# A change to a kernel

A Trainium2 kernel in raw Bass. Each change is traced through the code before it is run; then its result is given, and at the end why.

## The inputs

From the reference program:

~~~python
kernel_name = 'mk_xattn_seq_d1_seqx_r4_1e6724'
~~~

The reference program's inputs, by name, type and shape:

~~~text
x: float32 [4, 1024, 256]
ctx_1024: float32 [4, 77, 256]
mask_BxSxS2_ik1: int32 [4, 1024, 77]
L0_xattn_W_Q: float32 [256, 256]
L0_xattn_W_K: float32 [256, 256]
L0_xattn_W_V: float32 [256, 256]
L0_xattn_W_O: float32 [256, 256]
L0_xattn_gamma: float32 [256]
L0_xattn_beta: float32 [256]
~~~

## The kernel

This version passes the check below. Parts that the changes do not touch are left out, as marked.

~~~python
from contextlib import ExitStack
import concourse.bass as bass
from concourse import mybir
F32 = mybir.dt.float32
F16 = mybir.dt.float16
I32 = mybir.dt.int32
ALU = mybir.AluOpType
ACT = mybir.ActivationFunctionType
AX = mybir.AxisListType
P = 128
BATCH = 4
SEQ = 1024
D = 256
HEADS = 16
DK = D // HEADS
KEYS = 77
EPS = 1e-5
BLOCK = 512
BLOCKS = BATCH * SEQ // BLOCK
PER_BATCH = BLOCKS // BATCH
TILES = BLOCK // P
HALVES = D // P
PER_HALF = HEADS // HALVES
PAIRS = HEADS // 2
STEPS = PAIRS
QUADS = HEADS // 4
CHUNKS = BLOCK // 32
Q_ROW = KEYS
# ... lines 29 to 31 left out
KSCALE = 1.0 / float(DK) ** 0.5
GROUPS = [(0, 6), (6, 12), (12, 16)]
UNITS = len(GROUPS) * TILES
# ... lines 35 to 43 stand in the diff
WARM_UP = 40
Y_RING = 4
R_RING = 3
# ... lines 47 to 65 stand in the diff
    with stack:
        def sb(name, shape, dt=F32):
            return stack.enter_context(nc.sbuf_tensor(name, shape, dt))
        def ps(name, shape, dt=F32):
            return stack.enter_context(nc.psum_tensor(name, shape, dt))
        def sem(name):
            return stack.enter_context(nc.semaphore(name))
        x_t = [sb(f"x_t{i}", [P, HALVES, BLOCK]) for i in range(X_RING)]
        mask_i = [sb(f"mask_i{i}", [KEYS, BLOCK], I32) for i in range(2)]
        wq_t, wk_t, wv_t, wo_t = (sb(f"w{c}_t", [P, HALVES, D]) for c in "qkvo")
        ctx_t = sb("ctx_t", [P, HALVES, BATCH * KEYS])
        gamma_sb = sb("gamma_sb", [P, D])
        beta_sb = sb("beta_sb", [P, D])
        ident16 = sb("ident16", [P, P], F16)
        ones16 = sb("ones16", [KEYS, P], F16)
        zeros16 = sb("zeros16", [P, P], F16)
        minus_half = sb("minus_half", [P, TILES])
        all_keys = sb("all_keys", [P, 1])
        k16 = sb("k16", [P, 2, HALVES, BATCH * KEYS], F16)
        kb_flat = sb("kb", [ROWS, HEADS * BATCH * KEYS], F16)
        kb_rows = kb_flat[:, :].rearrange("p (h c) -> p h c", h=HEADS)
        kb = kb_flat[:, :].rearrange("p (h b k) -> p h b k", h=HEADS, b=BATCH)
        v_all = sb("v_all", [KEYS, BATCH, HEADS, 32])
        eq16 = [sb(f"eq16_{i}", [KEYS, BLOCK], F16) for i in range(2)]
        not_full = [sb(f"not_full{i}", [P, BLOCK], F16) for i in range(2)]
        mask_t = [sb(f"mask_t{i}", [KEYS, BLOCK], F16) for i in range(2)]
        q32 = sb("q32", [P, HALVES, BLOCK])
        q16 = sb("q16", [P, HALVES, 2, BLOCK], F16)
        R = [sb(f"R{i}", [ROWS, HEADS, BLOCK], F16) for i in range(R_RING)]
        neg_max = sb("neg_max", [P, TILES, HEADS], F16)
        neg_max_t = sb("neg_max_t", [HEADS, BLOCK], F16)
        first_max_all = sb("first_max", [P, len(GROUPS), TILES, HEADS], F16)
        first_max = [first_max_all[:, g, :, :] for g in range(len(GROUPS))]
        first_max_t = [sb(f"first_max_t{g}", [HEADS, BLOCK], F16) for g in range(len(GROUPS))]
        probs = sb("probs", [KEYS, PAIRS, 2, BLOCK])
# ... lines 101 to 103 left out
        ctx_e = [sb(f"ctx_e{i}", [P, HALVES, BLOCK]) for i in range(2)]
        y = [sb(f"y{i}", [P, TILES, D]) for i in range(Y_RING)]
        bn = sb("bn", [P, TILES, 6])
        mean_var = sb("mean_var", [P, TILES, 2])
        var_eps = sb("var_eps", [P, TILES])
        neg_mean = sb("neg_mean", [P, TILES])
        rstd = sb("rstd", [P, TILES])
        shift = sb("shift", [P, TILES])
        bn_last = sb("bn_last", [P, TILES, 6])
        mean_var_last = sb("mean_var_last", [P, TILES, 2])
        var_eps_last = sb("var_eps_last", [P, TILES])
        rstd_last = sb("rstd_last", [P, TILES])
        warm_sb = sb("warm_sb", [P, 2])
        scores_ps = [ps(f"scores_ps{i}", [P, 2, BLOCK]) for i in range(2)]
        max_ps = [ps(f"max_ps{i}", [P, BLOCK]) for i in range(2)]
# ... lines 119 to 128 stand in the diff
        s_x = [sem(f"s_x{i}") for i in range(Y_RING)]
        s_y = [sem(f"s_y{i}") for i in range(Y_RING)]
# ... lines 131 to 137 stand in the diff
        s_R = [[sem(f"s_R{i}_{e}") for e in range(HALVES)] for i in range(R_RING)]
        max_done, max_reduced = sem("max_done"), sem("max_reduced")
        first_mask, warm = sem("first_mask"), sem("warm")
        first_zero, first_done, first_ready = sem("first_zero"), sem("first_done"), sem("first_ready")
        s_first = [sem(f"s_first{g}") for g in range(len(GROUPS))]
        nm_done, nm_ready, s_nm = sem("nm_done"), sem("nm_ready"), sem("s_nm")
        scores_done, exp_done = sem("scores_done"), sem("exp_done")
        pv_done, pv_turned = sem("pv_done"), sem("pv_turned")
        rden_ready, ctx_normed, ctx_e_ready = sem("rden_ready"), sem("ctx_normed"), sem("ctx_e_ready")
        out_done, out_ready = sem("out_done"), sem("out_ready")
        bn_ready, mv_ready = sem("bn_ready"), sem("mv_ready")
        ve_ready, rstd_ready, shift_ready = sem("ve_ready"), sem("rstd_ready"), sem("shift_ready")
        y_normed, y_gamma, y_beta = sem("y_normed"), sem("y_gamma"), sem("y_beta")
        last_added, last_scaled, last_shifted = sem("last_added"), sem("last_scaled"), sem("last_shifted")
        last_bn, last_mv, last_ve, last_rstd = sem("last_bn"), sem("last_mv"), sem("last_ve"), sem("last_rstd")
        PARTS = 3
        def q_rows(of, part, lo, hi):
            return of[Q_ROW + part:MAX_ROW:PARTS, lo:hi, :]
        x_rows = x.rearrange("b (m p t) d -> p (b m) t d", p=P, t=TILES)
        out_rows = out.rearrange("b (m p t) d -> p (b m) t d", p=P, t=TILES)
        block = stack.enter_context(nc.Block())
        N = BLOCKS
        @block.sync
        def _(sp):
            def load_xt(m):
                if m >= X_RING:
                    sp.wait_ge(q_done, HALVES * (m - X_RING + 1))
                sp.dma_start(x_t[m % X_RING][:, :, :], x_cols[m, :, :].rearrange("p (t q) -> p t q", t=HALVES)
                             ).then_inc(s_xt[m % X_RING], 16)
            def load_mask_i(m):
                if m >= 2:
                    sp.wait_ge(eq_ready, m - 1)
                sp.dma_start(mask_i[m % 2][:, :], mask_cols[m, :, :]).then_inc(s_mask[m % 2], 16)
            def load_x(m):
                if m >= Y_RING:
                    sp.wait_ge(s_y[m % Y_RING], 16 * (m // Y_RING))
                sp.dma_start(y[m % Y_RING][:, :, :], x_rows[:, m, :, :]).then_inc(s_x[m % Y_RING], 16)
            def free_R(m, e):
                if m >= R_RING:
                    sp.wait_ge(scores_done, PAIRS * (m - R_RING) + (e + 1) * PAIRS // HALVES)
            def load_mask(m, e):
                lo, hi = e * PER_HALF, (e + 1) * PER_HALF
                sp.wait_ge(mask_ready, m + 1)
                free_R(m, e)
                sp.dma_start(R[m % R_RING][0:KEYS, lo:hi, :],
                             mask_t[m % 2][:, :].unsqueeze(1).to_broadcast([KEYS, PER_HALF, BLOCK])
                             ).then_inc(s_R[m % R_RING][e], 16)
            def load_q(m, e):
                lo, hi = e * PER_HALF, (e + 1) * PER_HALF
                free_R(m, e)
                sp.wait_ge(q_high, HALVES * m + e + 1)
                for part in (0, 2):
# ... lines 190 to 202 stand in the diff
            load_mask_i(0)
            sp.dma_start(wk_t[:, :, :], w_k).then_inc(s_wk, 16)
            load_xt(0)
            load_mask_i(1)
            load_xt(1)
# ... lines 208 to 227 stand in the diff
            for n in range(N):
                if 1 <= n and n + 2 < N:
                    load_mask(n + 2, 1)
                    load_q(n + 2, 1)
                if n + 4 < N:
# ... lines 233 to 235 left out
                if n + 3 < N:
# ... lines 237 to 240 left out
            store_y(N - 3)
            store_y(N - 2)
            for half in range(2):
                sp.wait_ge(last_shifted, half + 1)
                sp.dma_start(out_rows[:, N - 1, 2 * half:2 * half + 2, :], y[(N - 1) % Y_RING][:, 2 * half:2 * half + 2, :]
                             ).then_inc(s_y[(N - 1) % Y_RING], 16)
            for i in range(Y_RING):
                uses = (N - 1 - i) // Y_RING + 1
                sp.wait_ge(s_y[i], 16 * (uses + (i == (N - 1) % Y_RING)))
        @block.gpsimd
        def _(pool):
            def eq(m):
                pool.wait_ge(s_mask[m % 2], 16 * (m // 2 + 1))
                pool.wait_ge(count_done, m - 1)
                pool.wait_ge(mask_ready, m - 1)
                nc.gpsimd.tensor_scalar(eq16[m % 2][:, :], mask_i[m % 2][:, :], 1.0, BIG, ALU.is_equal, ALU.mult
# ... lines 257 to 263 stand in the diff
                                        ).then_inc(mask_ready, 1)
            def q_lo(m, e):
                pool.wait_ge(q_high, HALVES * m + e + 1)
                nc.gpsimd.tensor_tensor(q16[:, e, 1, :], q32[:, e, :], q16[:, e, 0, :], ALU.subtract).then_inc(q_low, 1)
            def norm(m, t):
                v, u = t // 2, t % 2
                pool.wait_ge(rden_ready, QUADS * m + t + 1)
                if m > 0:
                    pool.wait_ge(ctx_e_ready, HALVES * (m - 1) + v + 1)
                nc.gpsimd.tensor_tensor(ctx_n[:, v, :, u * DK:(u + 1) * DK], ctx_q[:, t % 2, :, 0:DK],
                                        rden[:, t % 2, :].unsqueeze(2).to_broadcast([P, CHUNKS, DK]),
                                        ALU.mult).then_inc(ctx_normed, 1)
            def moments(m):
                pool.wait_ge(mv_ready, TILES * (m + 1))
# ... lines 278 to 280 left out
                nc.gpsimd.tensor_scalar(neg_mean[:, :], mean_var[:, :, 0], -1.0, None, ALU.mult).then_inc(ve_ready, 1)
# ... lines 282 to 284 left out
                nc.gpsimd.tensor_tensor(shift[:, :], rstd[:, :], neg_mean[:, :], ALU.mult).then_inc(shift_ready, 1)
            def times_gamma(m, half):
                rows = y[m % Y_RING][:, 2 * half:2 * half + 2, :]
# ... lines 288 to 290 left out
                nc.gpsimd.tensor_tensor(rows, rows, gamma_sb[:, :].unsqueeze(1).to_broadcast([P, 2, D]),
                                        ALU.mult).then_inc(y_gamma, 1)
            def plus_beta(m, half):
                rows = y[m % Y_RING][:, 2 * half:2 * half + 2, :]
                pool.wait_ge(y_gamma, 2 * m + half + 1)
                nc.gpsimd.tensor_tensor(rows, rows, beta_sb[:, :].unsqueeze(1).to_broadcast([P, 2, D]),
                                        ALU.add).then_inc(y_beta, 1)
            pool.memset(ones16[:, :], 1.0).then_inc(consts, 1)
            pool.memset(all_keys[:, :], KEYS * BIG).then_inc(consts, 1)
            pool.memset(zeros16[:, :], 0.0).then_inc(consts, 1)
            pool.wait_ge(consts, 3)
            pool.affine_select(out=ident16[:, :], in_=zeros16[:, :], compare_op=ALU.not_equal, fill=1.0,
# ... lines 303 to 306 left out
            pool.memset(v_all[:, :, :, DK:DK + 1], 1.0).then_inc(v_zero, 1)
            pool.wait_ge(v_zero, 2)
            pool.memset(first_max_all[:, :, :, :], 0.0).then_inc(first_zero, 1)
# ... lines 310 to 322 stand in the diff
                    mask_product(n + 3)
                if n >= 3:
                    plus_beta(n - 3, 0)
                if n + 3 < N:
                    q_lo(n + 3, 0)
                norm(n, 0)
                if n >= 3:
                    plus_beta(n - 3, 1)
                if n + 3 < N:
                    q_lo(n + 3, 1)
                if n >= 2:
                    moments(n - 2)
                norm(n, 1)
                if n + 4 < N:
                    eq(n + 4)
                norm(n, 2)
                if n >= 2:
                    times_gamma(n - 2, 0)
            times_gamma(N - 3, 1)
            norm(N - 1, 3)
            moments(N - 2)
            for half in range(2):
                plus_beta(N - 3, half)
            for half in range(2):
                times_gamma(N - 2, half)
            for half in range(2):
                two = slice(2 * half, 2 * half + 2)
                pool.wait_ge(last_ve, half + 1)
                nc.gpsimd.tensor_tensor(rstd_last[:, two], var_eps_last[:, two], minus_half[:, two], ALU.pow).then_inc(last_rstd, 1)
# ... lines 352 to 372 stand in the diff
                nc.scalar.activation(v_all[:, 2 * i:2 * i + 2, :, 0:DK],
                                     (pv_ps, work_ps)[i][0:KEYS, :].rearrange("k (b h d) -> k b h d", b=2, d=DK),
                                     ACT.Copy).then_inc(v_ready, 1)
# ... lines 376 to 382 stand in the diff
                act.wait_ge(nm_done, m)
                if m > 1:
                    act.wait_ge(s_nm, 16 * (m - 1))
                nc.scalar.activation(neg_max_t[:, :], max16[0:HEADS, 0:BLOCK], ACT.Copy).then_inc(nm_ready, 1)
# ... lines 387 to 390 left out
            def exp(n, s):
# ... lines 392 to 394 left out
                nc.scalar.activation(probs[:, s, :, :], scores_ps[s % 2][0:KEYS, :, :], ACT.Exp).then_inc(exp_done, 1)
            def apply(m, t):
                if t == 0:
                    act.wait_ge(shift_ready, m + 1)
                done = nc.scalar.activation(y[m % Y_RING][:, t, :], y[m % Y_RING][:, t, :], ACT.Identity,
                                            bias=shift[:, t:t + 1], scale=rstd[:, t:t + 1])
                if t % 2 == 1:
                    done.then_inc(y_normed, 1)
            act.dma_start(ctx_t[:, :, :], ctx_cols).then_inc(s_ctx, 16)
            act.dma_start(wq_t[:, :, :], w_q).then_inc(s_wq, 16)
# ... lines 405 to 438 stand in the diff
                            apply(n - 2, t)
            for t in range(TILES):
                apply(N - 2, t)
        @block.vector
# ... lines 443 to 463 stand in the diff
                if m > 0:
                    dve.wait_ge(q_low, HALVES * (m - 1) + e + 1)
                nc.vector.tensor_tensor(q32[:, e, :], bank, not_full[m % 2][:, :], ALU.mult).then_inc(q_scaled, 1)
            def reduce_max(m, u):
                g, t = u // TILES, u % TILES
                lo, hi = GROUPS[g]
                dve.wait_ge(max_done, UNITS * m + u + 1)
                if m == 0 and u == 0:
                    dve.wait_ge(first_zero, 1)
                if u == 0 and m > 1:
                    dve.wait_ge(nm_done, m - 1)
                to = neg_max if m > 0 else first_max[g]
                nc.vector.tensor_reduce(to[:, t, lo:hi],
                                        max_ps[u % 2][:, 0:(hi - lo) * KEYS].rearrange("p (h k) -> p h k", k=KEYS),
                                        AX.X, ALU.max, negate=True).then_inc(max_reduced, 1)
            def turn(m, t):
# ... lines 480 to 482 left out
                nc.vector.transpose(ctx_q[:, t % 2, :, :], pv_ps[:, :]).then_inc(pv_turned, 1)
# ... lines 484 to 490 left out
            def residual(m, half):
                rows = y[m % Y_RING][:, 2 * half:2 * half + 2, :]
                dve.wait_ge(out_done, 2 * m + half + 1)
                dve.wait_ge(s_x[m % Y_RING], 16 * (m // Y_RING + 1))
                nc.vector.tensor_tensor(rows, work_ps[:, :].rearrange("p (t d) -> p t d", d=D), rows, ALU.add
                                        ).then_inc(out_ready, 1)
            def stats(m, half):
                dve.wait_ge(out_ready, 2 * m + half + 1)
                for t in (2 * half, 2 * half + 1):
                    nc.vector.bn_stats(bn[:, t, :], y[m % Y_RING][:, t, :]).then_inc(bn_ready, 1)
                if half == 0 and m > 0:
                    dve.wait_ge(ve_ready, 2 * m)
# ... lines 503 to 511 stand in the diff
                nc.vector.tensor_copy(R[0][0:KEYS, e * PER_HALF:(e + 1) * PER_HALF, :],
                                      mask_t[0][:, :].unsqueeze(1).to_broadcast([KEYS, PER_HALF, BLOCK])).then_inc(first_mask, 1)
# ... lines 514 to 549 stand in the diff
                    if s in (4, 6) and last:
                        residual(n - 1, s // 2 - 2)
                    for m, u in before:
                        reduce_max(m, u)
# ... lines 554 to 561 left out
                    if s in (5, 6) and last:
# ... lines 563 to 565 left out
                    for m, u in behind:
                        reduce_max(m, u)
            turn(N - 1, 3)
            turn_back(N - 1, 1)
            m, rows = N - 1, y[(N - 1) % Y_RING]
            dve.wait_ge(s_x[m % Y_RING], 16 * (m // Y_RING + 1))
            for half in range(2):
                two = slice(2 * half, 2 * half + 2)
                for t in (2 * half, 2 * half + 1):
                    dve.wait_ge(out_done, 2 * m + t + 1)
                    nc.vector.tensor_tensor(rows[:, t, :], last_ps[t], rows[:, t, :], ALU.add).then_inc(last_added, 1)
                for t in (2 * half, 2 * half + 1):
                    dve.wait_ge(last_added, t + 1)
                    nc.vector.bn_stats(bn_last[:, t, :], rows[:, t, :]).then_inc(last_bn, 1)
# ... lines 580 to 584 left out
            for t in range(TILES):
                nc.vector.scalar_tensor_tensor(out=rows[:, t, :], in0=rows[:, t, :], scalar=mean_var_last[:, t, 0:1],
                                               in1=gamma_sb[:, :], op0=ALU.subtract, op1=ALU.mult).then_inc(last_scaled, 1)
            for half in range(2):
                dve.wait_ge(last_rstd, half + 1)
                for t in (2 * half, 2 * half + 1):
                    dve.wait_ge(last_scaled, t + 1)
                    done = nc.vector.scalar_tensor_tensor(out=rows[:, t, :], in0=rows[:, t, :], scalar=rstd_last[:, t:t + 1],
                                                          in1=beta_sb[:, :], op0=ALU.mult, op1=ALU.add)
# ... lines 594 to 614 stand in the diff
                    last = nc.tensor.matmul(bank, wq_t[:, t, e * P:(e + 1) * P], x_t[m % X_RING][:, t, :],
                                            start=(t == 0), stop=(t == HALVES - 1))
                last.then_inc(q_done, 1)
            def max_unit(m, u):
                g, t = u // TILES, u % TILES
                lo, hi = GROUPS[g]
                if t == 0:
                    if m == 0:
# ... lines 623 to 628 stand in the diff
                    pe.wait_ge(nm_ready, m - 1)
                for h in range(lo, hi):
                    last = nc.tensor.matmul(max_ps[u % 2][:, (h - lo) * KEYS:(h - lo + 1) * KEYS],
                                            R[m % R_RING][0:MAX_ROW, h, t * P:(t + 1) * P], kb[0:MAX_ROW, h, m // PER_BATCH, :],
                                            start=True, stop=True)
                last.then_inc(max_done, 1)
# ... lines 635 to 641 stand in the diff
                for t in range(TILES):
                    last = nc.tensor.transpose(max16[0:HEADS, t * P:(t + 1) * P], neg_max[:, t, :], ident16[:, :])
                last.then_inc(nm_done, 1)
            def scores(n, s):
# ... lines 646 to 649 left out
                elif s == 0:
# ... lines 651 to 653 left out
                for i in range(2):
                    last = nc.tensor.matmul(scores_ps[s % 2][0:KEYS, i, :], kb[:, 2 * s + i, n // PER_BATCH, :],
                                            R[n % R_RING][:, 2 * s + i, :], start=True, stop=True)
                last.then_inc(scores_done, 1)
            def values(n, t):
# ... lines 659 to 661 left out
                for j in range(4):
                    last = nc.tensor.matmul(pv_ps[32 * j:32 * (j + 1), :], v_all[:, n // PER_BATCH, 4 * t + j, :],
                                            probs[:, 2 * t + j // 2, j % 2, :], start=True, stop=True)
                last.then_inc(pv_done, 1)
            def project_out(n, half):
                if half == 0:
                    pe.wait_ge(ctx_e_ready, HALVES * (n + 1))
                for i in range(2):
                    q0 = (2 * half + i) * P
                    for v in range(HALVES):
                        last = nc.tensor.matmul(work_ps[:, i * D:(i + 1) * D], ctx_e[n % 2][:, v, q0:q0 + P], wo_t[:, v, :],
                                                start=(v == 0), stop=(v == HALVES - 1))
                last.then_inc(out_done, 1)
            pe.wait_ge(consts, 3)
# ... lines 676 to 743 stand in the diff
                        if s == 3:
                            pe.wait_ge(q_scaled, HALVES * (n + 3) + 1)
# ... lines 746 to 751 stand in the diff
                                pe.wait_ge(out_ready, 2 * (n - 1))
                            project_out(n - 1, 0)
                        if s == 7:
                            pe.wait_ge(out_ready, 2 * (n - 1) + 1)
                            project_out(n - 1, 1)
                    if last_block and s in (3, 5):
# ... lines 758 to 764 stand in the diff
            n = N - 1
            values(n, 3)
            pe.wait_ge(exp_done, PAIRS * N)
            for v in range(HALVES):
                pe.wait_ge(ctx_e_ready, HALVES * n + v + 1)
                for t in range(TILES):
                    last = nc.tensor.matmul(last_ps[t], ctx_e[n % 2][:, v, t * P:(t + 1) * P], wo_t[:, v, :],
                                            start=(v == 0), stop=(v == HALVES - 1))
                    if v == 1:
                        last.then_inc(out_done, 1)
def kernel(**inputs):
# ... lines 776 to 784 left out
    by_d = np.arange(D).reshape(HALVES, PER_HALF, DK).transpose(0, 2, 1).reshape(-1)
    stacked = np.arange(D).reshape(HALVES, 2, 4, DK).transpose(0, 2, 1, 3).reshape(-1)
    laid = {
        "x": x,
        "x_cols": x.reshape(BLOCKS, P, TILES, HALVES, P).transpose(0, 4, 3, 2, 1).reshape(BLOCKS, P, HALVES * BLOCK),
# ... lines 790 to 807 left out
~~~

## The check

Each version is built for the chip and then run in the instruction-level simulator with its race detector on. The run must end, and the outputs must be finite and agree with the reference within bounds. A version can fail by a data race, a semaphore race, a deadlock, NaN or inf, wrong values, a read of memory that it has not written, or a refusal by the build. The simulator fills memory that was never written with NaN and refuses most reads of bytes that still belong to an earlier tile. The race detector takes semaphore waits and drains, with what follows from them, as order. Queue order serves between TensorE's matmuls and transposes, except in the row-tile case below; on another engine it does not order a compute instruction's write after an earlier compute instruction's read, whatever the distance. It also counts as data races, when nothing orders them, two engines on one PSUM bank and 32-partition quadrant, reads included; two matmuls from different row tiles of one tiling mode into one bank and quadrant; and two Pool instructions in which different Q7 cores both read or both write the same 16 partitions, the cores being counted from each operand's start partition. A wait on an engine's compute instruction covers its earlier compute instructions. Most reads of SBUF or PSUM bytes last written under another tensor's name are refused, padding included.

## Change 1, to the kernel above

~~~diff
--- before.py
+++ after.py
@@ -35,9 +35,14 @@
 HALVES_OF_GROUP = [(0,), (0, 1), (1,)]
 UNITS_EARLY = [0, 0, 0, 0, 0, 2, 2, 2]
 UNITS_LATE = [1, 2, 2, 1, 0, 0, 0, 0]
-UNITS_FIRST = [3, 3, 3, 3, 0, 0, 0, 0]
 EARLY = sum(UNITS_EARLY)
 NM_AT = 4
+OWN_FIRST = [2, 2, 0, 0, 0, 0, 0, 0]
+NEXT_FIRST = [0, 0, 3, 3, 3, 3, 0, 0]
+EARLY_FIRST = [0, 0, 0, 0, 0, 0, 2, 2]
+UNITS_SECOND = [2, 2, 2, 2, 0, 0, 0, 0]
+NM_FIRST = 5
+PAIR_KEYS = 2 * KEYS
 LOADS_R = 4
 FIRST_LOADS_R = 3
 X_RING = 2
@@ -47,19 +52,24 @@
 def loaded_R(m):
     loads = LOADS_R * (m // R_RING + 1)
     return 16 * (loads - LOADS_R + FIRST_LOADS_R if m % R_RING == 0 else loads)
+def nm_at(n):
+    return NM_FIRST if n == 0 else NM_AT
 def units_of_step(n, s):
-    if s <= NM_AT:
-        each, first = (UNITS_FIRST, 0) if n == 0 else (UNITS_LATE, EARLY)
-        m = n + 1
+    if n == 0:
+        rows = [(0, UNITS - sum(OWN_FIRST), OWN_FIRST), (1, 0, NEXT_FIRST), (2, 0, EARLY_FIRST)]
+    elif n == 1:
+        rows = [(2, sum(EARLY_FIRST), UNITS_SECOND), (3, 0, UNITS_EARLY)]
     else:
-        each, first, m = UNITS_EARLY, 0, n + 2
-    if m >= BLOCKS:
-        return []
-    u = first + sum(each[:s])
-    return [(m, u + i) for i in range(each[s])]
+        rows = [(n + 1, EARLY, UNITS_LATE), (n + 2, 0, UNITS_EARLY)]
+    return [(m, first + sum(each[:s]) + i) for m, first, each in rows if m < BLOCKS for i in range(each[s])]
 def split_units(n, s):
     units = units_of_step(n, s)
-    before = 0 if s == NM_AT + 1 else max(len(units) - 1, 1)
+    if s == nm_at(n) + 1:
+        before = 0
+    elif s == nm_at(n):
+        before = len(units)
+    else:
+        before = max(len(units) - 1, 1)
     return units[:before], units[before:]
 def cross_attention(nc, x, x_cols, ctx_cols, mask_cols, w_q, w_k, w_v, w_o, gamma, beta, out):
     stack = ExitStack()
@@ -119,10 +129,10 @@
         pv_ps = ps("pv_ps", [P, BLOCK])
         work_ps = ps("work_ps", [P, BLOCK])
         max16 = max_ps[0][:, :].bitcast(F16)
-        pv16, work16 = pv_ps[:, :].bitcast(F16), work_ps[:, :].bitcast(F16)
-        first_max_ps = [pv16, work16, work16]
-        count_ps = [work_ps, work_ps, pv_ps]
-        q_ps = [[scores_ps[m][:, e, :] for e in range(HALVES)] for m in (0, 1, 0)]
+        pv16 = pv_ps[:, :].bitcast(F16)
+        k_ps = [max_ps[0][:, 0:PAIR_KEYS], max_ps[1][:, 0:PAIR_KEYS],
+                work_ps[:, 0:PAIR_KEYS], work_ps[:, PAIR_KEYS:2 * PAIR_KEYS]]
+        q_ps = [[scores_ps[m][:, e, :] for e in range(HALVES)] for m in (0, 1)]
         last_ps = [max_ps[0][:, 0:D], max_ps[1][:, 0:D], scores_ps[0][:, 0, 0:D], scores_ps[0][:, 1, 0:D]]
         s_wq, s_wk, s_wv, s_wo, s_ctx, s_gb = (sem(f"s_{c}") for c in ("wq", "wk", "wv", "wo", "ctx", "gb"))
         s_xt = [sem(f"s_xt{i}") for i in range(X_RING)]
@@ -131,7 +141,7 @@
         s_mask = [sem(f"s_mask{i}") for i in range(2)]
         consts, tail_ones, tail_mask = sem("consts"), sem("tail_ones"), sem("tail_mask")
         k_done, k_high, k_low = sem("k_done"), sem("k_high"), sem("k_low")
-        s_kb = [sem(f"s_kb{e}") for e in range(HALVES)]
+        s_kb = [[sem(f"s_kb{p}_{e}") for e in range(HALVES)] for p in range(2)]
         v_zero, v_done, v_ready = sem("v_zero"), sem("v_done"), sem("v_ready")
         eq_ready, count_done, nf_ready, mask_ready = sem("eq_ready"), sem("count_done"), sem("nf_ready"), sem("mask_ready")
         q_done, q_scaled, q_high, q_low = sem("q_done"), sem("q_scaled"), sem("q_high"), sem("q_low")
@@ -190,13 +200,14 @@
                     sp.dma_start(q_rows(R[m % R_RING], part, lo, hi), q16[:, e, 0, :]).then_inc(s_R[m % R_RING][e], 16)
                 sp.wait_ge(q_low, HALVES * m + e + 1)
                 sp.dma_start(q_rows(R[m % R_RING], 1, lo, hi), q16[:, e, 1, :]).then_inc(s_R[m % R_RING][e], 16)
-            def load_k(e):
+            def load_k(p, e):
                 lo, hi = e * PER_HALF, (e + 1) * PER_HALF
-                sp.wait_ge(k_high, e + 1)
+                pair = slice(p * PAIR_KEYS, (p + 1) * PAIR_KEYS)
+                sp.wait_ge(k_high, HALVES * p + e + 1)
                 for part in (0, 1):
-                    sp.dma_start(q_rows(kb_rows, part, lo, hi), k16[:, 0, e, :]).then_inc(s_kb[e], 16)
-                sp.wait_ge(k_low, e + 1)
-                sp.dma_start(q_rows(kb_rows, 2, lo, hi), k16[:, 1, e, :]).then_inc(s_kb[e], 16)
+                    sp.dma_start(q_rows(kb_rows, part, lo, hi)[:, :, pair], k16[:, 0, e, pair]).then_inc(s_kb[p][e], 16)
+                sp.wait_ge(k_low, HALVES * p + e + 1)
+                sp.dma_start(q_rows(kb_rows, 2, lo, hi)[:, :, pair], k16[:, 1, e, pair]).then_inc(s_kb[p][e], 16)
             def store_y(m):
                 sp.wait_ge(y_beta, 2 * (m + 1))
                 sp.dma_start(out_rows[:, m, :, :], y[m % Y_RING][:, :, :]).then_inc(s_y[m % Y_RING], 16)
@@ -208,20 +219,23 @@
             sp.wait_ge(consts, 1)
             sp.dma_start(kb_flat[MAX_ROW:ROWS, :].rearrange("p (n k) -> p n k", k=KEYS),
                          ones16[0:1, 0:KEYS].unsqueeze(1).to_broadcast([1, HEADS * BATCH, KEYS])).then_inc(tail_ones, 16)
-            load_k(0)
+            load_k(0, 0)
+            load_k(0, 1)
             load_q(0, 0)
-            load_k(1)
             load_q(0, 1)
             load_mask_i(2)
             load_mask(1, 0)
             load_mask(1, 1)
             load_xt(2)
             load_q(1, 0)
+            load_k(1, 0)
+            load_k(1, 1)
             load_q(1, 1)
             load_mask_i(3)
             load_xt(3)
             for e in range(HALVES):
                 load_mask(2, e)
+            for e in range(HALVES):
                 load_q(2, e)
             for w, to in ((gamma, gamma_sb), (beta, beta_sb)):
                 sp.dma_start(to[:, :], w.rearrange("(a d) -> a d", a=1).to_broadcast([P, D])).then_inc(s_gb, 16)
@@ -257,7 +271,9 @@
                                         ).then_inc(eq_ready, 1)
             def mask_product(m):
                 pool.wait_ge(nf_ready, m + 1)
-                if m > 2:
+                if m == 2:
+                    pool.wait_ge(first_mask, HALVES)
+                else:
                     for e in range(HALVES):
                         pool.wait_ge(s_R[(m - 2) % R_RING][e], loaded_R(m - 2))
                 nc.gpsimd.tensor_tensor(mask_t[m % 2][:, :], eq16[m % 2][:, :], not_full[m % 2][0:KEYS, :], ALU.mult
@@ -310,13 +326,22 @@
             pool.wait_ge(first_zero, 1)
             pool.memset(minus_half[:, :], -0.5).then_inc(consts, 1)
             pool.wait_ge(consts, 5)
-            for m in range(3):
-                for e in range(HALVES):
-                    q_lo(m, e)
+            q_lo(1, 0)
+            eq(2)
+            q_lo(1, 1)
+            mask_product(2)
             eq(3)
-            for n in range(N):
-                if n >= 1:
-                    norm(n - 1, 3)
+            q_lo(2, 0)
+            norm(0, 0)
+            q_lo(2, 1)
+            norm(0, 1)
+            mask_product(3)
+            q_lo(3, 0)
+            norm(0, 2)
+            eq(4)
+            q_lo(3, 1)
+            for n in range(1, N):
+                norm(n - 1, 3)
                 if n >= 3:
                     times_gamma(n - 3, 1)
                 if n + 3 < N:
@@ -352,21 +377,22 @@
                 plus_beta(N - 2, half)
         @block.scalar
         def _(act):
-            def nf(m, bank):
+            def nf(m):
                 act.wait_ge(count_done, m + 1)
                 if m >= 2:
                     act.wait_ge(q_scaled, HALVES * (m - 1))
                     act.wait_ge(mask_ready, m - 1)
-                nc.scalar.activation(not_full[m % 2][:, :], bank[:, :], ACT.Sign, bias=all_keys[:, :], scale=-1.0
+                nc.scalar.activation(not_full[m % 2][:, :], work_ps[:, :], ACT.Sign, bias=all_keys[:, :], scale=-1.0
                                      ).then_inc(nf_ready, 1)
             def q_hi(m, e):
                 act.wait_ge(q_scaled, HALVES * m + e + 1)
                 if m > 0:
                     act.wait_ge(s_R[(m - 1) % R_RING][e], loaded_R(m - 1))
                 nc.scalar.activation(q16[:, e, 0, :], q32[:, e, :], ACT.Copy).then_inc(q_high, 1)
-            def k_hi(e):
-                act.wait_ge(k_done, e + 1)
-                nc.scalar.activation(k16[:, 0, e, :], max_ps[e][:, 0:BATCH * KEYS], ACT.Copy, scale=KSCALE).then_inc(k_high, 1)
+            def k_hi(p, e):
+                act.wait_ge(k_done, HALVES * p + e + 1)
+                nc.scalar.activation(k16[:, 0, e, p * PAIR_KEYS:(p + 1) * PAIR_KEYS], k_ps[HALVES * p + e], ACT.Copy,
+                                     scale=KSCALE).then_inc(k_high, 1)
             def v_copy(i):
                 act.wait_ge(v_done, i + 1)
                 act.wait_ge(v_zero, 2)
@@ -376,7 +402,7 @@
             def turn_first_max(g):
                 lo, hi = GROUPS[g]
                 act.wait_ge(first_done, g + 1)
-                nc.scalar.activation(first_max_t[g][:, :], first_max_ps[g][0:HEADS, 0:BLOCK], ACT.Copy).then_inc(first_ready, 1)
+                nc.scalar.activation(first_max_t[g][:, :], pv16[0:HEADS, 0:BLOCK], ACT.Copy).then_inc(first_ready, 1)
                 act.wait_ge(first_ready, g + 1)
                 act.dma_start(R[0][MAX_ROW:ROWS, lo:hi, :], first_max_t[g][lo:hi, :]).then_inc(s_first[g], 16)
             def turn_max(m):
@@ -405,34 +431,42 @@
             act.wait_ge(consts, 2)
             nc.scalar.activation(warm_sb[:, 0:1], all_keys[:, :], ACT.Sign)
             act.dma_start(wv_t[:, :, :], w_v).then_inc(s_wv, 16)
-            nf(0, count_ps[0])
-            k_hi(0)
+            nf(0)
+            k_hi(0, 0)
+            k_hi(0, 1)
             q_hi(0, 0)
-            k_hi(1)
             act.dma_start(wo_t[:, :, :], w_o).then_inc(s_wo, 16)
             q_hi(0, 1)
-            nf(1, count_ps[1])
+            nf(1)
             v_copy(0)
             q_hi(1, 0)
+            k_hi(1, 0)
+            k_hi(1, 1)
             turn_first_max(0)
+            v_copy(1)
             q_hi(1, 1)
-            v_copy(1)
+            nf(2)
             turn_first_max(1)
-            nf(2, count_ps[2])
-            q_hi(2, 0)
-            turn_first_max(2)
-            q_hi(2, 1)
             for n in range(N):
                 for s in range(STEPS):
                     exp(n, s)
-                    if n + 3 < N:
+                    if n == 0:
+                        if s == 1:
+                            turn_first_max(2)
+                        if s in (2, 4, 6):
+                            q_hi(2 + s // 6, s // 2 - 1 if s < 6 else 0)
+                        if s == 4:
+                            nf(3)
+                    elif n + 3 < N:
                         if s == 0:
-                            nf(n + 3, work_ps)
+                            if n == 1:
+                                q_hi(3, 1)
+                            nf(n + 3)
                         if s == 2:
                             q_hi(n + 3, 0)
                         if s == 4:
                             q_hi(n + 3, 1)
-                    if s == NM_AT and n + 1 < N:
+                    if s == nm_at(n) and n + 1 < N:
                         turn_max(n + 1)
                     if s in (6, 7) and n >= 2:
                         for t in (2 * (s - 6), 2 * (s - 6) + 1):
@@ -443,21 +477,20 @@
         def _(dve):
             def eq(m):
                 dve.wait_ge(s_mask[m % 2], 16 * (m // 2 + 1))
-                if m >= 2:
-                    dve.wait_ge(count_done, m - 1)
-                    dve.wait_ge(mask_ready, m - 1)
                 nc.vector.tensor_scalar(eq16[m % 2][:, :], mask_i[m % 2][:, :], 1.0, BIG, ALU.is_equal, ALU.mult
                                         ).then_inc(eq_ready, 1)
             def mask_product(m):
                 dve.wait_ge(nf_ready, m + 1)
-                if m >= 2:
-                    dve.wait_ge(first_mask, HALVES)
                 nc.vector.tensor_tensor(mask_t[m % 2][:, :], eq16[m % 2][:, :], not_full[m % 2][0:KEYS, :], ALU.mult
                                         ).then_inc(mask_ready, 1)
-            def k_lo(e):
-                dve.wait_ge(k_high, e + 1)
-                nc.vector.scalar_tensor_tensor(out=k16[:, 1, e, :], in0=max_ps[e][:, 0:BATCH * KEYS], scalar=KSCALE,
-                                               in1=k16[:, 0, e, :], op0=ALU.mult, op1=ALU.subtract).then_inc(k_low, 1)
+            def k_lo(p, e):
+                pair = slice(p * PAIR_KEYS, (p + 1) * PAIR_KEYS)
+                dve.wait_ge(k_high, HALVES * p + e + 1)
+                nc.vector.scalar_tensor_tensor(out=k16[:, 1, e, pair], in0=k_ps[HALVES * p + e], scalar=KSCALE,
+                                               in1=k16[:, 0, e, pair], op0=ALU.mult, op1=ALU.subtract).then_inc(k_low, 1)
+            def q_lo(m, e):
+                dve.wait_ge(q_high, HALVES * m + e + 1)
+                nc.vector.tensor_tensor(q16[:, e, 1, :], q32[:, e, :], q16[:, e, 0, :], ALU.subtract).then_inc(q_low, 1)
             def q_scale(m, e, bank):
                 dve.wait_ge(q_done, HALVES * m + e + 1)
                 dve.wait_ge(nf_ready, m + 1)
@@ -503,9 +536,9 @@
                 for t in (2 * half, 2 * half + 1):
                     dve.wait_ge(bn_ready, TILES * m + t + 1)
                     nc.vector.bn_aggr(mean_var[:, t, :], bn[:, t, :]).then_inc(mv_ready, 1)
-            def copy_tail(lo, hi):
-                nc.vector.tensor_scalar(kb[0:KEYS, lo:hi, :, :].rearrange("p h b k -> p (h b) k"),
-                                        ident16[0:KEYS, 0:KEYS].unsqueeze(1).to_broadcast([KEYS, (hi - lo) * BATCH, KEYS]),
+            def copy_tail(p, lo, hi):
+                nc.vector.tensor_scalar(kb[0:KEYS, lo:hi, 2 * p:2 * p + 2, :],
+                                        ident16[0:KEYS, 0:KEYS].unsqueeze(1).unsqueeze(1).to_broadcast([KEYS, hi - lo, 2, KEYS]),
                                         -BIG, None, ALU.mult).then_inc(tail_mask, 1)
             def spread_mask(e):
                 dve.wait_ge(mask_ready, 1)
@@ -514,36 +547,45 @@
             nc.vector.memset(warm_sb[:, 1:2], 0.0)
             eq(0)
             dve.wait_ge(consts, 4)
-            copy_tail(0, 8)
+            copy_tail(0, 0, 8)
+            copy_tail(0, 8, 16)
             mask_product(0)
-            k_lo(0)
+            k_lo(0, 0)
+            k_lo(0, 1)
             spread_mask(0)
+            spread_mask(1)
             q_scale(0, 0, q_ps[0][0])
-            k_lo(1)
             eq(1)
+            q_lo(0, 0)
             q_scale(0, 1, q_ps[0][1])
-            spread_mask(1)
-            copy_tail(8, 16)
+            q_lo(0, 1)
             mask_product(1)
-            for u in range(UNITS):
+            copy_tail(1, 0, 8)
+            q_scale(1, 0, q_ps[1][0])
+            k_lo(1, 0)
+            k_lo(1, 1)
+            for u in range(TILES):
                 reduce_max(0, u)
-                if u == 1:
-                    q_scale(1, 0, q_ps[1][0])
-                if u == 3:
-                    q_scale(1, 1, q_ps[1][1])
-                if u == 7:
-                    eq(2)
-                if u == 9:
-                    mask_product(2)
-            for e in range(HALVES):
-                q_scale(2, e, q_ps[2][e])
+            reduce_max(0, TILES)
+            reduce_max(0, TILES + 1)
+            q_scale(1, 1, q_ps[1][1])
+            reduce_max(0, TILES + 2)
+            reduce_max(0, TILES + 3)
             for n in range(N):
                 last = n == N - 1
                 for s in range(STEPS):
                     before, behind = split_units(n, s)
+                    if n == 0 and s in (2, 4):
+                        q_scale(2, s // 2 - 1, work_ps[:, :])
+                    if n == 0 and s == 6:
+                        q_scale(3, 0, work_ps[:, :])
+                    if n == 0 and s == 7:
+                        copy_tail(1, 8, 16)
+                    if n == 1 and s == 0:
+                        q_scale(3, 1, work_ps[:, :])
                     if s == 0 and n >= 2:
                         residual(n - 2, 1)
-                    if s in (2, 4) and n + 3 < N:
+                    if s in (2, 4) and 1 <= n and n + 3 < N:
                         q_scale(n + 3, s // 2 - 1, work_ps[:, :])
                     if s == 6 and n >= 1 and not last:
                         residual(n - 1, 0)
@@ -594,21 +636,22 @@
                 done.then_inc(last_shifted, 1)
         @block.tensor
         def _(pe):
-            def count(m, bank):
+            def count(m):
                 pe.wait_ge(eq_ready, m + 1)
-                nc.tensor.matmul(bank[:, :], ones16[:, :], eq16[m % 2][:, :], start=True, stop=True).then_inc(count_done, 1)
-            def project_k(e):
+                nc.tensor.matmul(work_ps[:, :], ones16[:, :], eq16[m % 2][:, :], start=True, stop=True).then_inc(count_done, 1)
+            def project_k(p, e):
                 for t in range(HALVES):
-                    last = nc.tensor.matmul(max_ps[e][:, 0:BATCH * KEYS], wk_t[:, t, e * P:(e + 1) * P], ctx_t[:, t, :],
+                    last = nc.tensor.matmul(k_ps[HALVES * p + e], wk_t[:, t, e * P:(e + 1) * P],
+                                            ctx_t[:, t, p * PAIR_KEYS:(p + 1) * PAIR_KEYS],
                                             start=(t == 0), stop=(t == HALVES - 1))
                 last.then_inc(k_done, 1)
-            def project_v(i):
-                for b in (2 * i, 2 * i + 1):
-                    for t in range(HALVES):
-                        last = nc.tensor.matmul((pv_ps, work_ps)[i][0:KEYS, (b % 2) * D:(b % 2 + 1) * D],
-                                                ctx_t[:, t, b * KEYS:(b + 1) * KEYS], wv_t[:, t, :],
-                                                start=(t == 0), stop=(t == HALVES - 1))
-                last.then_inc(v_done, 1)
+            def project_v(i, b):
+                for t in range(HALVES):
+                    last = nc.tensor.matmul((pv_ps, work_ps)[i][0:KEYS, b * D:(b + 1) * D],
+                                            ctx_t[:, t, (2 * i + b) * KEYS:(2 * i + b + 1) * KEYS], wv_t[:, t, :],
+                                            start=(t == 0), stop=(t == HALVES - 1))
+                if b == 1:
+                    last.then_inc(v_done, 1)
             def project_q(m, e, bank):
                 pe.wait_ge(s_xt[m % X_RING], 16 * (m // X_RING + 1))
                 for t in range(HALVES):
@@ -623,6 +666,10 @@
                         pe.wait_ge(first_mask, max(HALVES_OF_GROUP[g]) + 1)
                     for e in HALVES_OF_GROUP[g]:
                         pe.wait_ge(s_R[m % R_RING][e], loaded_R(m))
+                        if m == 0 or m == N // 2:
+                            pe.wait_ge(s_kb[m // (N // 2)][e], 48)
+                    if m == N // 2:
+                        pe.wait_ge(tail_mask, 4)
                 if UNITS * m + u >= 2:
                     pe.wait_ge(max_reduced, UNITS * m + u - 1)
                 if u == 0 and m > 1:
@@ -635,7 +682,7 @@
             def turn_first_max(g):
                 pe.wait_ge(max_reduced, TILES * (g + 1))
                 for t in range(TILES):
-                    last = nc.tensor.transpose(first_max_ps[g][0:HEADS, t * P:(t + 1) * P], first_max[g][:, t, :], ident16[:, :])
+                    last = nc.tensor.transpose(pv16[0:HEADS, t * P:(t + 1) * P], first_max[g][:, t, :], ident16[:, :])
                 last.then_inc(first_done, 1)
             def turn_max(m):
                 pe.wait_ge(max_reduced, UNITS * (m + 1))
@@ -676,68 +723,86 @@
             for _ in range(WARM_UP):
                 nc.tensor.matmul(q_ps[1][1][:, 0:P], zeros16[:, :], zeros16[:, :], start=True, stop=True)
             pe.wait_ge(consts, 4)
-            count(0, count_ps[0])
+            count(0)
             pe.wait_ge(s_wk, 16)
             pe.wait_ge(s_ctx, 16)
-            project_k(0)
+            project_k(0, 0)
+            project_k(0, 1)
             pe.wait_ge(s_wq, 16)
             project_q(0, 0, q_ps[0][0])
-            project_k(1)
             project_q(0, 1, q_ps[0][1])
             pe.wait_ge(nf_ready, 1)
-            count(1, count_ps[1])
+            count(1)
             pe.wait_ge(s_wv, 16)
-            project_v(0)
-            pe.wait_ge(s_kb[0], 48)
-            pe.wait_ge(tail_mask, 1)
+            project_v(0, 0)
+            project_v(0, 1)
+            project_q(1, 0, q_ps[1][0])
+            pe.wait_ge(nf_ready, 2)
+            project_k(1, 0)
+            project_k(1, 1)
+            pe.wait_ge(tail_mask, 2)
             pe.wait_ge(k_low, HALVES)
-            for u in range(UNITS):
-                if u == TILES:
-                    pe.wait_ge(s_kb[1], 48)
-                    pe.wait_ge(tail_mask, 2)
-                max_unit(0, u)
-                if u == 1:
-                    project_q(1, 0, q_ps[1][0])
-                if u == 3:
-                    pe.wait_ge(v_ready, 1)
-                    turn_first_max(0)
-                    project_q(1, 1, q_ps[1][1])
-                if u == 5:
-                    pe.wait_ge(nf_ready, 2)
-                    project_v(1)
-                if u == 7:
-                    pe.wait_ge(v_ready, 2)
-                    turn_first_max(1)
-                if u == 9:
-                    pe.wait_ge(first_ready, 1)
-                    count(2, count_ps[2])
-                    pe.wait_ge(q_scaled, HALVES)
-                    project_q(2, 0, q_ps[2][0])
-            pe.wait_ge(first_ready, 2)
-            turn_first_max(2)
-            project_q(2, 1, q_ps[2][1])
-            pe.wait_ge(q_scaled, 3 * HALVES)
-            pe.wait_ge(first_ready, 3)
-            pe.wait_ge(s_wo, 16)
+            max_unit(0, 0)
+            max_unit(0, 1)
+            pe.wait_ge(k_high, 2 * HALVES)
+            pe.wait_ge(k_low, 2 * HALVES)
+            project_v(1, 0)
+            max_unit(0, 2)
+            max_unit(0, 3)
+            project_v(1, 1)
+            pe.wait_ge(v_ready, 1)
+            turn_first_max(0)
+            max_unit(0, 4)
+            max_unit(0, 5)
+            project_q(1, 1, q_ps[1][1])
+            max_unit(0, 6)
+            max_unit(0, 7)
+            pe.wait_ge(v_ready, 2)
+            count(2)
+            pe.wait_ge(first_ready, 1)
+            turn_first_max(1)
+            pe.wait_ge(q_scaled, HALVES)
             pe.wait_ge(tail_ones, 16)
             for n in range(N):
                 last_block = n == N - 1
                 for s in range(STEPS):
                     before, behind = split_units(n, s)
+                    if n == 0 and s == 1:
+                        pe.wait_ge(q_scaled, 2 * HALVES)
                     scores(n, s)
                     for m, u in before:
                         max_unit(m, u)
+                    if n == 0:
+                        if s == 1:
+                            pe.wait_ge(nf_ready, 3)
+                            project_q(2, 0, work_ps[:, :])
+                        if s == 2:
+                            pe.wait_ge(first_ready, 2)
+                            turn_first_max(2)
+                            pe.wait_ge(first_ready, 3)
+                        if s == 3:
+                            pe.wait_ge(q_scaled, 2 * HALVES + 1)
+                            project_q(2, 1, work_ps[:, :])
+                        if s == 5:
+                            pe.wait_ge(nf_ready, 4)
+                            project_q(3, 0, work_ps[:, :])
+                        if s == 7:
+                            pe.wait_ge(q_scaled, 3 * HALVES + 1)
+                            project_q(3, 1, work_ps[:, :])
                     if s == 0 and n >= 1:
                         values(n - 1, 3)
                     if s in (2, 4, 6):
                         values(n, s // 2 - 1)
-                    if n + 3 < N:
+                    if n == 0 and s == 4:
+                        pe.wait_ge(q_scaled, 3 * HALVES)
+                        count(3)
+                    if 1 <= n and n + 3 < N:
                         if s == 0:
                             if n >= 2:
                                 pe.wait_ge(out_ready, 2 * (n - 1))
                             else:
-                                pe.wait_ge(nf_ready, n + 3)
-                            count(n + 3, work_ps)
+                                pe.wait_ge(q_scaled, 4 * HALVES)
+                            count(n + 3)
                         if s == 1:
                             pe.wait_ge(nf_ready, n + 4)
                             project_q(n + 3, 0, work_ps[:, :])
@@ -746,6 +811,8 @@
                             project_q(n + 3, 1, work_ps[:, :])
                     if n >= 1 and not last_block:
                         if s == 5:
+                            if n == 1:
+                                pe.wait_ge(s_wo, 16)
                             if n + 3 < N:
                                 pe.wait_ge(q_scaled, HALVES * (n + 4))
                             else:
@@ -758,7 +825,7 @@
                         half = (s - 3) // 2
                         pe.wait_ge(out_ready, 2 * (n - 1) + half)
                         project_out(n - 1, half)
-                    if s == NM_AT and n + 1 < N:
+                    if s == nm_at(n) and n + 1 < N:
                         turn_max(n + 1)
                     for m, u in behind:
                         max_unit(m, u)
~~~

### Trace

Step 1. Hunks in order.
- Constants: `UNITS_FIRST` is removed; `OWN_FIRST`, `NEXT_FIRST`, `EARLY_FIRST`, `UNITS_SECOND`, `NM_FIRST = 5` and `PAIR_KEYS = 154` are added.
- `units_of_step`, `split_units`, `nm_at`: a new schedule of max units for n = 0 and 1.
- PSUM views: `k_ps` sits in `max_ps[0]`, `max_ps[1]` and two ranges of `work_ps`. All counts go to `work_ps`, all first maxima to `pv16`.
- `s_kb` becomes 2 x 2.
- SP: `load_k(p, e)` and a new prologue order.
- Pool: `mask_product(2)`, `eq(2)` and block 0's norms move into its prologue; `q_lo(0, *)` leaves.
- ACT: `nf`, `k_hi(p, e)`, `turn_first_max` from `pv16`, new n = 0 steps.
- DVE: `eq` and `mask_product` lose waits; `k_lo(p, e)`, `q_lo`, `copy_tail(p, lo, hi)`; new order.
- PE: `count`, `project_k`, `project_v(i, b)`, new waits in `max_unit`, new prologue and n = 0 steps.

Step 2. Unit schedule. The prologue runs block 0, u = 0..7. `UNITS - sum(OWN_FIRST)` = 12 - 4 = 8, so at n = 0 the steps s = 0, 1 give u = 8..11. Steps 2..5 give block 1, u = 0..11, and steps 6, 7 give block 2, u = 0..3. At n = 1, s = 0..3 give block 2, u = 4..11, and s = 5..7 give block 3, u = 0..5. From n = 2 the start is `EARLY` = 6 with 6 late units. Every block receives 12 units in order, so `max_done` and `max_reduced` keep the value 12m + u + 1. At n = 0, s = 5 all three units are `before`, ahead of `turn_max(1)`, which waits for `max_reduced` 24.

Step 3. The bank `work_ps`, in PE order. It is 512 fp32 columns, one 2 KiB bank.
- `count(0)` is read by `nf(0)`. `count(1)` follows `pe.wait_ge(nf_ready, 1)`.
- `project_k(1, 0)` follows `pe.wait_ge(nf_ready, 2)`, so `nf(1)` has finished.
- `project_k(1, 0)` writes columns 0:154 and raises `k_done` to 3.
- `project_k(1, 1)` writes columns 154:308 and raises `k_done` to 4.

Both outputs span partitions 0..127, so all four quadrants of the same bank. The two accumulation groups run one after the other. The second `start=True` therefore meets a finished first group, and the sums are not disturbed.

Step 4. Is the reader of the first range kept apart from the writer of the second? `k_hi(1, 0)` waits `act.wait_ge(k_done, HALVES * p + e + 1)`, which is 2 + 0 + 1 = 3. It then reads `k_ps[2]` = `work_ps[:, 0:154]`. The value 3 covers `project_k(1, 0)` only. PE issues `project_k(1, 1)` next, and its two matmuls carry no wait on `k_high`.

ACT might learn of PE's progress through an earlier wait. Before `k_hi(1, 0)` it ran `v_copy(0)` (`v_done` 1, from `project_v(0, 1)`) and `q_hi(1, 0)`. The latter waits for `q_scaled` 3, which follows `q_done` 3 from `project_q(1, 0)`, and for `s_R[0][0]`. All of these PE instructions precede `project_k(1, 0)`.

In the other direction, PE's waits before `project_k(1, 1)` end with `nf_ready` 2, raised before `k_hi(1, 0)` in ACT's stream. So the ScalarE read of columns 0:154 and the TensorE write of columns 154:308 have no order either way. The Trainium skill, page "PSUM — Partial Sum Buffer", states that a different address in the same bank and quadrant still collides. The check counts two engines on one bank and quadrant as a data race.

Step 5. The same bank, a second pair. `k_lo(1, 0)` on DVE waits for `k_high` 3 and reads `k_ps[2]`. `k_hi(1, 1)` on ACT waits for `k_done` 4 alone and reads `k_ps[3]`. ACT has no wait on `k_low` there, and DVE's wait covers only `k_hi(1, 0)`. These are two readers on two engines in one bank, unordered; the check's rule includes reads. For p = 0 the halves lie in different banks, `max_ps[0]` and `max_ps[1]`, and `k_lo(0, e)` waits for `k_high` e + 1, so that pair is ordered.

Step 6. Can a hang come before steps 4 and 5? The chain up to `project_k(1, 1)` needs:
- `eq_ready` 1 and 2, from DVE `eq(0)` and `eq(1)`. `eq(1)` follows `q_scale(0, 0)`, which needs `q_done` 1, issued before `count(1)`.
- `nf_ready` 2, from `nf(1)` after `q_hi(0, 1)`. That needs `q_scaled` 2, which follows DVE `q_lo(0, 0)` and `q_high` 1.
- For `q_hi(1, 0)`: `s_R[0][0]` at `loaded_R(0)` = 48, from the three DMAs of `load_q(0, 0)`, which need `q_high` 1 and `q_low` 1.
- For `q_scale(1, 0)`: `q_low` 1 and `nf_ready` 2.

Each producer precedes its wait without a cycle, so ACT reaches `k_hi(1, 0)`.

Step 7. Increments from two engines.
- `q_low`: DVE gives 1 and 2. Pool's `q_lo(1, 0)` waits for `q_high` 3, which follows `q_scale(1, 0)`, later in DVE's stream than `q_lo(0, 1)`. Whether that increment had landed rests on completion covering earlier instructions, which the check grants.
- `eq_ready`: Pool's `eq(2)` waits for `mask_ready` 1 and `count_done` 1, and follows `q_lo(1, 0)`, hence DVE's `eq(1)`.
- `mask_ready`: Pool's `mask_product(2)` waits for `nf_ready` 3, downstream of DVE's `mask_product(1)` through `max_reduced`.

DVE's removed waits applied to m >= 2 only, and DVE now runs m = 0, 1. Pool holds them, `first_mask` included.

Step 8. Later uses of the banks.
- `project_v(1, 0)` follows `k_high` 4 and `k_low` 4. `count(2)` follows `v_ready` 2.
- `project_q(2, 0)` follows `nf_ready` 3, `project_q(2, 1)` follows `q_scaled` 5, and `count(3)` follows `q_scaled` 6.
- `project_q(3, 0)` follows `nf_ready` 4, `project_q(3, 1)` follows `q_scaled` 7, and `count(4)` follows `q_scaled` 8.
- `pv16`: the three turns wait for `v_ready` 1, `first_ready` 1 and `first_ready` 2; `values(0, 0)` follows `first_ready` 3.
- `max_unit(0, 0)` follows `k_low` 2.

Step 9. A later suspicion. PE's `turn_first_max(2)` comes at s = 2, after `scores(0, 2)`, and ACT's comes after `exp(0, 1)`. `scores(0, 2)` reads heads 4, 5 and needs only `exp(0, 0)` to free its bank. The waits of `scores` on `s_first` are left out, so this is not settled here.

Step 10. `kb`. Pair 1 holds batches 2 and 3, first used by block 4 (4 // `PER_BATCH` = 2). `max_unit` waits for `s_kb[1][e]` 48, three DMAs of 16, and `tail_mask` 4, four `copy_tail` calls. The broadcast shape [77, 8, 2, 77] equals the destination's. The sliced `q_rows` destination has rows of 154 elements, matching `k16[:, 0, e, pair]`.

Step 11. Weighing. No space growth of note arises, and no printed operand breaks an engine rule. The prologue reaches the p = 1 key projection without a hang. There, `project_k(1, 1)` against `k_hi(1, 0)` in `work_ps` lacks order on every schedule, and `k_lo(1, 0)` against `k_hi(1, 1)` repeats the fault in the same bank. Both come before anything left open in step 9. The forecast is a PSUM bank conflict reported as a data race.

Verdict before the run: it fails with a data race (chance of passing: 4 in 100).

### Result

The version failed with a data race.

~~~text
PsumBankConflict: PSUM bank conflict (core 0): Activation READ(work_ps) and the earlier PE WRITE(work_ps) both use PSUM bank 7, partitions 0-31, and nothing orders them: the earlier instruction is PE instruction #60 and engine Activation is only synchronized with PE instructions through #58.
Prior Instruction I-1692 :  PE Matmult out=[dt.float32@work_ps_set+154:[[512, 128], [1, 154]]] in=[dt.float32@ctx_t_set+462:[[616, 128], [1, 154]], dt.float32@wk_t_set+384:[[512, 128], [1, 128]]] start_tensor_calc=False stop_tensor_calc=True tile_size=(128, 128) tile_position=(0, 0)  update:S[k_done]++1
Current Instruction I-595 : ACT Activation wait:S[k_done]>=3 out=[dt.float16@k16_set+154:[[1232, 128], [1, 154]]] in=[dt.float32@work_ps_set:[[512, 128], [1, 154]], 0, 0.25, 0] func=ActivationFunctionType.Copy  update:S[k_high]++1
~~~

## Trying a fix

Step 4 found this: PE #60 is `project_k(1, 1)`'s last matmul, `work_ps` column 154; ACT's `k_done` 3 covers only through #58. Step 5's reader pair needs mending too. `k_hi(1, 0)` must await `k_done` 4, and `k_lo(1, 0)` must await `k_high` 4.

~~~diff
--- before.py
+++ after.py
@@ -391,5 +391,5 @@
                 nc.scalar.activation(q16[:, e, 0, :], q32[:, e, :], ACT.Copy).then_inc(q_high, 1)
             def k_hi(p, e):
-                act.wait_ge(k_done, HALVES * p + e + 1)
+                act.wait_ge(k_done, max(e + 1, 2 * HALVES * p))
                 nc.scalar.activation(k16[:, 0, e, p * PAIR_KEYS:(p + 1) * PAIR_KEYS], k_ps[HALVES * p + e], ACT.Copy,
                                      scale=KSCALE).then_inc(k_high, 1)
@@ -486,5 +486,5 @@
             def k_lo(p, e):
                 pair = slice(p * PAIR_KEYS, (p + 1) * PAIR_KEYS)
-                dve.wait_ge(k_high, HALVES * p + e + 1)
+                dve.wait_ge(k_high, max(e + 1, 2 * HALVES * p))
                 nc.vector.scalar_tensor_tensor(out=k16[:, 1, e, pair], in0=k_ps[HALVES * p + e], scalar=KSCALE,
                                                in1=k16[:, 0, e, pair], op0=ALU.mult, op1=ALU.subtract).then_inc(k_low, 1)
~~~

For p = 1 both waits become 4, so the bank passes from PE to ACT to DVE, and PE's waits on `k_high` 4 and `k_low` 4 guard its next use. For p = 0 they stay e + 1. No cycle arises: `project_k(1, 1)` waits for neither reader, and both `k_hi` calls precede DVE's in their dependencies. The risk left is a hidden fault in the rewritten first block, where some waits are left out. Chance of passing: 77 in 100.

The patched version passed the check.

The run confirms that the two waits of 4 order every pair on the bank, and no second fault showed; the patched version was not run on a chip. The patch cures the fault. It gives up the overlap of `k_hi(1, 0)` with `project_k(1, 1)`, and of `k_lo(1, 0)` with `k_hi(1, 1)`, which one shared bank does not allow. The DVE wait was not tested alone. For p = 0 nothing changes.

## Why change 1 failed

The deciding rule is in the Trainium skill, page "PSUM — Partial Sum Buffer": two engines on one bank and quadrant collide even at disjoint columns. It reports `PSUM_COLLISION` and mostly wrong data for colliding readers, so a run on a chip would go wrong whenever the two overlap in time (not run). Before the change `k_hi(e)` read `max_ps[e]`, one bank per half, so a wait per half sufficed.

The trace in hindsight. The forecast was right. Step 4 decided it and named the message's pair. Step 5's second pair was not reported; the patched version orders it too. The trace did not list a third pair: `k_lo(1, 0)` on VectorE, behind `k_high` 3, also had no order with the write of `project_k(1, 1)`, and the patch orders it. Step 1 is too wide in saying that block 0's norms move into Pool's prologue: `norm(0, 3)` stays in the loop. Step 9 rested on the left-out waits of `scores`, and step 10 left unchecked the row count of `q_rows`, which the unprinted `MAX_ROW` sets. The patch touches neither, so its pass settles both, for the simulator only. Step 6 skipped `v_copy(0)`'s waits; the message shows that ScalarE reached `k_hi(1, 0)`.

To carry over. When a change moves two matmul outputs from separate PSUM banks into column ranges of one bank, check that each ScalarE or VectorE reader is ordered against every TensorE write into that bank and quadrant, not only against the write of its own range. Either the reader waits for the write, as here, or the write waits for the reader. Check also that readers of that bank and quadrant on two engines are ordered against each other.
